# A change to a kernel

A Trainium2 kernel in raw Bass. Each change is traced through the code before it is run; then its result is given, and at the end why.

## The inputs

From the reference program:

~~~python
kernel_name = 'mk_adj_preln_d1_adj_r2_1b1718'
_drawn_inputs = setup_inputs
def setup_inputs(seed: int=0):
    np.random.seed(seed)
    _w = jnp.asarray
    def _rec_inputs():
        import jax
        import jax.numpy as jnp
        _gk = jax.random.key(seed)
        x = -0.0001538 + 1 * jax.random.normal(jax.random.fold_in(_gk, 1), (128, 128, 384), jnp.float32)
        _a = jax.random.bernoulli(jax.random.fold_in(_gk, 2), 0.125, (128, 128, 128))
        _a = jnp.logical_or(_a, jnp.swapaxes(_a, -1, -2))
        _a = jnp.logical_or(_a, jnp.eye(128, dtype=bool))
        adj = _a
        return (x, adj)
    x, adj = _rec_inputs()
    def _L0_gnn_setup():
        import jax, jax.numpy as jnp
        import numpy as np
        B, S, H = (4, 1024, 384)
        NUM_HEADS = 6
        HEAD_SIZE = H // NUM_HEADS
        NEG = -9000000000000000.0
        def _heads(x):
            b, s, _ = x.shape
            return x.reshape(b, s, NUM_HEADS, HEAD_SIZE).transpose(0, 2, 1, 3)
        key = jax.random.key(seed)
        ks = jax.random.split(key, 10)
        seq_inputs = jax.random.normal(ks[0], (B, S, H), dtype=jnp.float32)
        gm = jax.random.randint(ks[1], (B, S, S), 0, 2) > 0
        graph_mask = gm | jnp.eye(S, dtype=bool)[None]
        sc = 1.0 / np.sqrt(H)
        Wq = jax.random.normal(ks[2], (H, H), dtype=jnp.float32) * sc
        bq = jnp.zeros((H,), dtype=jnp.float32)
        Wk = jax.random.normal(ks[3], (H, H), dtype=jnp.float32) * sc
        bk = jnp.zeros((H,), dtype=jnp.float32)
        Wv = jax.random.normal(ks[4], (H, H), dtype=jnp.float32) * sc
        bv = jnp.zeros((H,), dtype=jnp.float32)
        Wf = jax.random.normal(ks[5], (H, H), dtype=jnp.float32) * sc
        bf = jnp.zeros((H,), dtype=jnp.float32)
        return {'seq_inputs': seq_inputs, 'Wq': Wq, 'bq': bq, 'Wk': Wk, 'bk': bk, 'Wv': Wv, 'bv': bv, 'Wf': Wf, 'bf': bf, 'graph_mask': graph_mask}
    _L0_gnn_all = _L0_gnn_setup()
    _L0_gnn_in = {k: v for k, v in _L0_gnn_all.items() if k in ('Wq', 'bq', 'Wk', 'bk', 'Wv', 'bv', 'Wf', 'bf')}
    del _L0_gnn_all
    return {'x': x, 'adj': adj, 'L0_gnn_Wq': _L0_gnn_in['Wq'], 'L0_gnn_bq': _L0_gnn_in['bq'], 'L0_gnn_Wk': _L0_gnn_in['Wk'], 'L0_gnn_bk': _L0_gnn_in['bk'], 'L0_gnn_Wv': _L0_gnn_in['Wv'], 'L0_gnn_bv': _L0_gnn_in['bv'], 'L0_gnn_Wf': _L0_gnn_in['Wf'], 'L0_gnn_bf': _L0_gnn_in['bf']}
def setup_inputs(seed=0):
    import zlib
    import numpy as np
    out = dict(_drawn_inputs(seed))
    spreads = {'L0_gnn_bq': (0.0, 0.8),
     'L0_gnn_bk': (0.0, 0.8),
     'L0_gnn_bv': (0.0, 0.1),
     'L0_gnn_bf': (0.0, 0.1)}
    factors = {}
    for name, (base, spread) in spreads.items():
        noise = np.random.default_rng([zlib.crc32(name.encode()), seed]).standard_normal(out[name].shape)
        drawn = base * np.exp(spread * noise) if base else spread * noise
        out[name] = jnp.asarray(drawn.astype(out[name].dtype))
    for name, factor in factors.items():
        out[name] = (out[name] * factor).astype(out[name].dtype)
    return out
~~~

## The kernel

This version passes the check below. Parts that the changes do not touch are left out, as marked.

~~~python
from contextlib import ExitStack
import concourse.bass as bass
from concourse import mybir
F32 = mybir.dt.float32
F16 = mybir.dt.float16
I32 = mybir.dt.int32
U8 = mybir.dt.uint8
ALU = mybir.AluOpType
ACT = mybir.ActivationFunctionType
AX = mybir.AxisListType
GRAPHS, NODES, FEAT = 128, 128, 384
HEADS, HEAD = 6, 64
PAIRS = HEADS // 2
KT = FEAT // 128
GROUP = 4
COLS = GROUP * NODES
DUOS = GRAPHS // 2
RING = 4
NEG = -9000000000000000.0
EPS = 1e-5
SCALE = 1.0 / HEAD ** 0.5
LOAD, STATS, NORM, TURN, AHEAD, VALUES = 7, 6, 5, 4, 2, 1
CONTEXT, LATE = 2, 3
EXPONENT = 0x7F800000
TOP = 16.0
TINY = 2.0 ** -100
FIRST, LOOP_END = 4, 56
ENDING = DUOS - 2
def graph_attention(nc, x, adj, Wq, bq, Wk, bk, Wv, bv, Wf, bf, out):
    ctx = ExitStack()
    with ctx:
        def sb(name, shape, dt=F32):
            return ctx.enter_context(nc.sbuf_tensor(name, shape, dt))
        def ps(name, shape):
            return ctx.enter_context(nc.psum_tensor(name, shape, F32))
        def sem(name):
            return ctx.enter_context(nc.semaphore(name))
        w_raw = {n: sb(f"w_raw_{n}", [128, KT, FEAT]) for n in "qkvf"}
        w_hi = {n: sb(f"w_hi_{n}", [128, KT, FEAT], F16) for n in "qkvf"}
        w_lo = {n: sb(f"w_lo_{n}", [128, KT, FEAT], F16) for n in "qkvf"}
        qk_bias = sb("qk_bias", [128, 2, PAIRS])
        bv_col = sb("bv_col", [128, KT])
        bv_wide = sb("bv_wide", [128, KT, 128])
        bf_rows = sb("bf_rows", [128, FEAT])
        out_bias = sb("out_bias", [128, FEAT])
        largest = sb("largest", [128, 4])
        largest_bias = sb("largest_bias", [128, 2])
        overall = sb("overall", [4, 1])
        bounded = sb("bounded", [4, 1])
        power = sb("power", [4, 1])
        diagonal = sb("diagonal", [4, 4])
        inverse = sb("inverse", [128, 4])
        w_scale = sb("w_scale", [128, 4])
        step_of = sb("step_of", [128, 4])
        unscale = sb("unscale", [128, 2])
        ident = sb("ident", [128, 128])
        ones = sb("ones", [128, 128])
# ... lines 58 to 85 left out
        y = sb("y", [128, 2, FEAT])
        ps_s = ps("ps_s", [128, 2, 2, 512])
        ps_qk = [ps(f"ps_qk{i}", [128, COLS]) for i in range(2)]
        ps_m = ps("ps_m", [128, 2, 512])
        w_loaded = {n: sem(f"w_loaded_{n}") for n in "qkvf"}
        b_loaded = sem("b_loaded")
        bv_loaded = sem("bv_loaded")
        bf_loaded = sem("bf_loaded")
        w_hi_ready = sem("w_hi_ready")
        w_lo_ready = sem("w_lo_ready")
        scale_step = sem("scale_step")
        largest_ready = sem("largest_ready")
        largest_ps = sem("largest_ps")
        diagonal_ready = sem("diagonal_ready")
        power_ps = sem("power_ps")
        scale_ready = sem("scale_ready")
        unscale_ready = sem("unscale_ready")
        pool_const = sem("pool_const")
        bv_ready = sem("bv_ready")
        ob_ps = sem("ob_ps")
        ob_ready = sem("ob_ready")
        x_loaded = [sem(f"x_loaded{r}") for r in range(RING)]
        xr_loaded = [sem(f"xr_loaded{r}") for r in range(RING)]
        adj_loaded = [sem(f"adj_loaded{p}") for p in range(2)]
        bn_done = sem("bn_done")
# ... lines 111 to 120 left out
        v_ps = sem("v_ps")
        v_hi_ready = sem("v_hi_ready")
        v_ready = sem("v_ready")
# ... lines 124 to 140 left out
        def valid(u):
            return not isinstance(u, int) or 0 <= u < DUOS
        def wait(eng, semaphore, value):
            if not isinstance(value, int) or value > 0:
                eng.wait_ge(semaphore, value)
        def slots(eng, slot, weights=lambda t: None):
            for t in range(-LOAD, FIRST):
                weights(t)
# ... lines 149 to 154 left out
        TILE = [(0, 0), (1, 0), (1, 1), (0, 1), (1, 2), (0, 2)]
# ... lines 156 to 158 left out
        block = ctx.enter_context(nc.Block())
        @block.sync
        def _(sp):
            def load_weight(n, w):
                sp.dma_start(w_raw[n][:, :, :], w.rearrange("(k p) n -> p k n", p=128)).then_inc(w_loaded[n], 16)
            def weights(t):
                column = lambda b: b.rearrange("(k p) -> p k", p=128)
                if t == 1 - LOAD:
                    load_weight("q", Wq)
                    load_weight("k", Wk)
                if t == 2 - LOAD:
                    load_weight("v", Wv)
                    load_weight("f", Wf)
                    with nc.allow_non_contiguous_dma(reason="bias vectors, once"):
                        sp.dma_start(bv_col[:, :], column(bv)).then_inc(bv_loaded, 16)
                        for i, b in enumerate((bq, bk)):
                            sp.dma_start(qk_bias[:, i, :], column(b)).then_inc(b_loaded, 16)
                    sp.dma_start(bf_rows[:, :], bf.rearrange("(a n) -> a n", a=1).to_broadcast([128, FEAT])
                                 ).then_inc(bf_loaded, 16)
            def slot(t, k):
                static = isinstance(t, int)
                if valid(t + LOAD):
                    u, r = t + LOAD, (k + LOAD) % RING
                    if static and t < FIRST:
                        wait(sp, h_ready, u - RING + 1)
                    else:
                        wait(sp, h_lo_ready, t + TURN + 1)
                    sp.dma_start(x_in[:, r, :, :], x_rows[:, bass.ds(2 * u, 2), :]).then_inc(x_loaded[r], 16)
                def store_first():
                    if valid(t - LATE):
                        wait(sp, y_ready, 2 * (t - LATE) + 1)
                        sp.dma_start(out_rows[:, bass.ds(2 * (t - LATE), 1), :].rearrange("n g f -> n (g f)"),
                                     x_res[:, (k - LATE) % RING, 0, :] if static and t - LATE >= ENDING else y[:, 0, :]
                                     ).then_inc(stored[0], 16)
                def turn_h():
                    if valid(t + TURN):
                        u, b = t + TURN, (k + TURN) % 2
                        if static:
                            wait(sp, h_lo_ready, u + 1)
                            wait(sp, v_ps, 2 * t + 2)
                            wait(sp, qk_ps, 3 * t + 6 if t >= 0 else 0)
                        sp.dma_start_transpose(ht[:, ((k + TURN) % RING) // 2, (k + TURN) % 2, :, :].rearrange("p a (g n) -> p (a g) n", g=2),
                                               h_parts[:, b, :, :].rearrange("p a n -> p (a n)")).then_inc(h_turned[b], 16)
                def load_residual():
                    if valid(t):
                        if not static or t >= FIRST:
                            wait(sp, parts_lo, 2 * t - 1)
                        sp.dma_start(x_res[:, k, :, :], x_rows[:, bass.ds(2 * t, 2), :]).then_inc(xr_loaded[k], 16)
                def turn_first():
                    if valid(t - 1):
                        if static:
                            wait(sp, parts_lo, 2 * t - 1)
                        sp.dma_start_transpose(pt[:, (k - 1) % 2, 0, :, :], parts[:, (k - 1) % 2, 0, :, :].rearrange("p a n -> p (a n)")
                                               ).then_inc(turned[(k - 1) % 2][0], 16)
                def store_second():
                    if valid(t - LATE):
                        wait(sp, y_ready, 2 * (t - LATE) + 2)
                        sp.dma_start(out_rows[:, bass.ds(2 * (t - LATE) + 1, 1), :].rearrange("n g f -> n (g f)"),
                                     x_res[:, (k - LATE) % RING, 1, :] if static and t - LATE >= ENDING else y[:, 1, :]
                                     ).then_inc(stored[1], 16)
                def turn_second():
                    if valid(t - 1):
                        if static:
                            wait(sp, parts_lo, 2 * t)
                        sp.dma_start_transpose(pt[:, (k - 1) % 2, 1, :, :], parts[:, (k - 1) % 2, 1, :, :].rearrange("p a n -> p (a n)")
                                               ).then_inc(turned[(k - 1) % 2][1], 16)
# ... lines 225 to 231 left out
                    store_first()
                    turn_h()
                    load_residual()
                    turn_first()
                    store_second()
                    turn_second()
                if k % 2 == 0 and valid(t + 2) and (not static or t >= -2):
                    at = 1 - k // 2
                    wait(sp, mask_ready, t)
                    sp.dma_start(adj_in[:, at, :, :], adj_rows[:, bass.ds(2 * t + GROUP, GROUP), :]
                                 ).then_inc(adj_loaded[at], 16)
            slots(sp, slot, weights)
            for i in range(2):
                sp.wait_ge(stored[i], 16 * DUOS)
        @block.tensor
        def _(pe):
            mm = nc.tensor.matmul
            def split_product(psum, parts_a, parts_b, inc):
                todo = [(a, b, i) for i in range(KT) for a, b in ((0, 0), (0, 1), (1, 0))]
                for n, (a, b, i) in enumerate(todo):
                    last = mm(psum, parts_a[a](i), parts_b[b](i), start=n == 0, stop=n == len(todo) - 1)
                last.then_inc(*inc)
            def output_bias():
                pe.wait_ge(bv_ready, 1)
                pe.wait_ge(w_loaded["f"], 16)
                for i in range(KT):
                    last = mm(ps_s[:, 0, 0, 0:FEAT], bv_wide[:, i, :], w_raw["f"][:, i, :], start=i == 0, stop=i == KT - 1)
                last.then_inc(ob_ps, 1)
            def weights(t):
                if t == -4:
                    pe.wait_ge(largest_ready, 1)
                    nc.tensor.transpose(ps_s[0:4, 0, 1, 0:128], largest[:, :], ident[:, :]).then_inc(largest_ps, 1)
                if t == -3:
                    pe.wait_ge(diagonal_ready, 1)
                    mm(ps_s[:, 0, 1, 128:132], ones[0:4, :], diagonal[:, :], start=True, stop=True).then_inc(power_ps, 1)
                    output_bias()
            pe.wait_ge(pool_const, 6)
            def slot(t, k):
                static = isinstance(t, int)
                def qk_tile(i):
                    if not valid(t + AHEAD):
                        return
                    tile = 3 * (k % 2) + i
                    wn, pair = "qk"[TILE[tile][0]], TILE[tile][1]
                    group, at = 1 - k // 2, slice(pair * 128, (pair + 1) * 128)
                    if k % 2 == 0 and i == 0:
                        for b in range(2):
                            wait(pe, h_turned[b], 8 * (t + AHEAD) + 16)
                    if static and t == -AHEAD and i < 2:
                        wait(pe, w_lo_ready, 1 + i)
                    wait(pe, qk_out, 3 * (t + AHEAD) + i - 1)
                    split_product(ps_qk[(k + i) % 2].rearrange("p (d n) -> p d n", d=2),
                                  [lambda i: w_hi[wn][:, i, at], lambda i: w_lo[wn][:, i, at]],
                                  [lambda i: ht[:, group, :, i, :], lambda i: ht[:, group, :, KT + i, :]], (qk_ps, 1))
                def values(i):
                    u = t + VALUES
                    if not valid(u):
                        return
                    ku = (k + VALUES) % RING
                    if i == 0:
                        wait(pe, ct_lo_ready, t - 2)
                        if static and u == 0:
                            wait(pe, w_lo_ready, 3)
                    else:
                        wait(pe, y_ready, 2 * (t - LATE) + 1)
                    at = slice(i * NODES, (i + 1) * NODES)
                    split_product(ps_m[:, i, 0:FEAT],
                                  [lambda n: ht[:, ku // 2, ku % 2, n, at], lambda n: ht[:, ku // 2, ku % 2, KT + n, at]],
                                  [lambda n: w_hi["v"][:, n, :], lambda n: w_lo["v"][:, n, :]], (v_ps, 1))
                def projection(i):
                    u = t - LATE
                    if not valid(u):
                        return
                    to, b = ps_m[:, 1 - i, 0:FEAT], (k - LATE) % 2
                    if static and u >= ENDING:
                        to = ps_s[:, i, 0, 0:FEAT] if u == ENDING else ps_qk[i][:, 0:FEAT]
                        wait(pe, ct_lo_ready, 2 * u - ENDING + 1 + i)
                    elif i == 0:
                        wait(pe, ct_lo_ready, u + 1)
                        if static and u == 0:
                            wait(pe, w_lo_ready, 4)
                    elif valid(t + VALUES):
                        wait(pe, v_ready, 2 * (t + VALUES) + 1)
                    split_product(to, [lambda n: ct_hi[:, b, i, n, :], lambda n: ct_lo[:, b, i, n, :]],
                                  [lambda n: w_hi["f"][:, n, :], lambda n: w_lo["f"][:, n, :]], (proj_ps, 1))
# ... lines 317 to 371 left out
                if static and t > DUOS:
                    context(0, t - 2, (k - 2) % RING)
                    projection(0)
                    context(1, t - 2, (k - 2) % RING)
                    projection(1)
                    return
                qk_tile(0)
                qk_tile(1)
                projection(0)
                values(0)
                qk_tile(2)
                values(1)
                projection(1)
# ... lines 385 to 387 left out
                context(1, t - CONTEXT, (k - CONTEXT) % RING)
                context(0, t - CONTEXT, (k - CONTEXT) % RING)
            slots(pe, slot, weights)
        @block.scalar
        def _(act):
            activation = nc.scalar.activation
            def upper_weights():
                act.wait_ge(scale_ready, 1)
                for n in "qkvf":
                    i = "qkvf".index(n)
                    activation(w_hi[n][:, :, :], w_raw[n][:, :, :], ACT.Copy, scale=w_scale[:, i:i + 1]
                               ).then_inc(w_hi_ready, 1)
            def weights(t):
                if t == -3:
                    upper_weights()
            def slot(t, k):
                static = isinstance(t, int)
                def qk_upper(i):
                    if not valid(t + AHEAD):
                        return
                    which, pair = TILE[3 * (k % 2) + i]
                    wait(act, qk_ps, 3 * (t + AHEAD) + i + 1)
                    if k % 2 == 0 and i == 0:
                        wait(act, scores_ps, 2 * t)
                    if static and t == -AHEAD and i == 0:
                        wait(act, unscale_ready, 3)
                    activation((q_hi, k_hi)[which][:, 1 - k // 2, pair, :], ps_qk[(k + i) % 2][:, :], ACT.Identity,
                               bias=qk_bias[:, which, pair:pair + 1]).then_inc(qk_hi_ready, 1)
                def v_upper(i):
                    u = t + VALUES
                    if not valid(u):
                        return
                    wait(act, v_ps, 2 * u + 1 + i)
                    wait(act, ct_ps, u - RING + 1)
                    activation(v_hi[:, (k + VALUES) % RING, i, :], ps_m[:, i, 0:FEAT], ACT.Copy).then_inc(v_hi_ready, 1)
                def exponentials(i, odd, u=t - 1, b=(k - 1) % 2):
                    if not valid(u):
                        return
                    if odd == 0:
                        wait(act, max_ready, 2 * u + 1 + i)
                    for hd in range(odd * PAIRS, (odd + 1) * PAIRS):
                        last = activation(s[:, b, i, hd, :], s[:, b, i, hd, :], ACT.Exp,
                                          bias=neg_max[:, b, i, hd:hd + 1], accum_out=sums[:, b, i, hd:hd + 1])
                    if odd == 1:
                        last.then_inc(exp_done, 1)
# ... lines 433 to 449 left out
                def upper_probs(i):
                    u = t - 1
                    if not valid(u):
                        return
                    wait(act, probs_ready, 2 * u + 1 + i)
                    b = (k - 1) % 2
                    wait(act, turned[b][i], 8 * (u - b))
                    activation(parts[:, (k - 1) % 2, i, 0, :], s[:, (k - 1) % 2, i, :, :].rearrange("p h n -> p (h n)"),
                               ACT.Copy).then_inc(parts_hi, 1)
                def norm(i):
                    u, r, b = t + NORM, (k + NORM) % RING, (k + NORM) % 2
                    if not valid(u):
                        return
                    if i == 0:
                        wait(act, norm_ready, u + 1)
                        wait(act, h_lo_ready, u - 1)
                    last = activation(h[:, b, :, i, :], x_in[:, r, i, :].rearrange("p (a n) -> p a n", a=KT), ACT.Relu,
                                      bias=shift[:, b, i, 1:2], scale=rstd[:, b, i, 1:2])
                    if i == 1:
                        last.then_inc(h_ready, 1)
                def upper_h():
                    u, b = t + NORM, (k + NORM) % 2
                    if not valid(u):
                        return
                    wait(act, h_ready, u + 1)
                    wait(act, h_turned[b], 8 * (u - b))
                    activation(h_parts[:, b, 0, :], h[:, b, :, :, :].rearrange("p a g n -> p (a g n)"), ACT.Copy
                               ).then_inc(h_hi_ready, 1)
# ... lines 478 to 487 left out
                    v_upper(0)
                    exponentials(0, 0, t, k % 2)
                    exponentials(0, 1, t, k % 2)
                    v_upper(1)
                    upper_probs(1)
                    return
                upper_context()
                exponentials(0, 0)
                qk_upper(0)
                exponentials(0, 1)
                exponentials(1, 0)
                qk_upper(1)
                exponentials(1, 1)
# ... lines 501 to 510 left out
        def _(dve):
            tt = nc.vector.tensor_tensor
            scalar = nc.vector.tensor_scalar
            def low_weights(names):
                for n in names:
                    i = "qkvf".index(n)
                    dve.wait_ge(w_hi_ready, i + 1)
                    nc.vector.scalar_tensor_tensor(out=w_lo[n][:, :, :], in0=w_raw[n][:, :, :],
                                                   scalar=w_scale[:, i:i + 1], in1=w_hi[n][:, :, :],
                                                   op0=ALU.mult, op1=ALU.subtract).then_inc(w_lo_ready, 1)
            def largest_of(n):
                i = "qkvf".index(n)
                dve.wait_ge(w_loaded[n], 16)
                nc.vector.tensor_reduce(largest[:, "qkvf".index(n):"qkvf".index(n) + 1], w_raw[n][:, :, :], AX.XY, ALU.max,
                                        apply_absolute_value=True).then_inc(scale_step, 1)
            def largest_of_bias():
                dve.wait_ge(b_loaded, 32)
                nc.vector.tensor_reduce(largest_bias[:, :], qk_bias[:, :, :], AX.X, ALU.max,
                                        apply_absolute_value=True).then_inc(scale_step, 1)
                dve.wait_ge(scale_step, 5)
                tt(largest[:, 0:2], largest[:, 0:2], largest_bias[:, :], ALU.max).then_inc(largest_ready, 1)
            def common_power():
                dve.wait_ge(largest_ps, 1)
                nc.vector.tensor_reduce(overall[:, :], ps_s[0:4, 0, 1, 0:128], AX.X, ALU.max).then_inc(scale_step, 1)
                dve.wait_ge(scale_step, 6)
                scalar(bounded[:, :], overall[:, :], TINY, None, ALU.max).then_inc(scale_step, 1)
                dve.wait_ge(scale_step, 7)
                scalar(power[:, :].bitcast(I32), bounded[:, :].bitcast(I32), EXPONENT, None, ALU.bitwise_and
                       ).then_inc(scale_step, 1)
                dve.wait_ge(scale_step, 8)
                tt(diagonal[:, :], ident[0:4, 0:4], power[:, :].to_broadcast([4, 4]), ALU.mult
                   ).then_inc(diagonal_ready, 1)
            def scales():
                dve.wait_ge(power_ps, 1)
                nc.vector.reciprocal(inverse[:, :], ps_s[:, 0, 1, 128:132]).then_inc(scale_step, 1)
                dve.wait_ge(scale_step, 9)
                scalar(w_scale[:, :], inverse[:, :], TOP, None, ALU.mult).then_inc(scale_ready, 1)
                scalar(step_of[:, :], ps_s[:, 0, 1, 128:132], 1.0 / TOP, None, ALU.mult).then_inc(scale_step, 1)
                dve.wait_ge(scale_ready, 1)
                tt(qk_bias[:, :, :], qk_bias[:, :, :], w_scale[:, 0:2].unsqueeze(2).to_broadcast([128, 2, PAIRS]),
                   ALU.mult).then_inc(unscale_ready, 1)
                dve.wait_ge(scale_step, 10)
                scalar(unscale[:, 0:1], step_of[:, 0:1], step_of[:, 1:2], SCALE, ALU.mult, ALU.mult
                       ).then_inc(unscale_ready, 1)
                tt(unscale[:, 1:2], step_of[:, 2:3], step_of[:, 3:4], ALU.mult).then_inc(unscale_ready, 1)
            def output_bias():
                dve.wait_ge(ob_ps, 1)
                dve.wait_ge(bf_loaded, 16)
                tt(out_bias[:, :], ps_s[:, 0, 0, 0:FEAT], bf_rows[:, :], ALU.add).then_inc(ob_ready, 1)
            def weights(t):
                if t == -5:
                    largest_of("q")
                    largest_of("k")
                if t == -4:
                    largest_of("v")
                    largest_of("f")
                    largest_of_bias()
                    common_power()
                    scales()
                if t == -3:
                    low_weights("qk")
                    output_bias()
                if t == -1:
                    low_weights("vf")
            def slot(t, k):
                static = isinstance(t, int)
                def residual(i, u=t - LATE):
                    if not valid(u):
                        return
                    wait(dve, proj_ps, 2 * u + 1 + i)
                    if i == 0:
                        wait(dve, xb_ready, u + 1)
                    if static and u >= ENDING:
                        to = x_res[:, u % RING, i, :]
                        nc.vector.scalar_tensor_tensor(out=to, in0=ps_s[:, i, 0, 0:FEAT] if u == ENDING else ps_qk[i][:, 0:FEAT],
                                                       scalar=unscale[:, 1:2], in1=to, op0=ALU.mult, op1=ALU.add
                                                       ).then_inc(y_ready, 1)
                        return
                    wait(dve, stored[i], 16 * u)
                    ku = u % RING if static else (k - LATE) % RING
                    nc.vector.scalar_tensor_tensor(out=y[:, i, :], in0=ps_m[:, 1 - i, 0:FEAT], scalar=unscale[:, 1:2],
                                                   in1=x_res[:, ku, i, :], op0=ALU.mult, op1=ALU.add
                                                   ).then_inc(y_ready, 1)
                def qk_lower(i):
                    if not valid(t + AHEAD):
                        return
                    which, pair = TILE[3 * (k % 2) + i]
                    wait(dve, qk_hi_ready, 3 * (t + AHEAD) + i + 1)
                    upper = (q_hi, k_hi)[which][:, 1 - k // 2, pair, :]
                    lower = (q_lo, k_lo)[which][:, 1 - k // 2, pair, :]
                    nc.vector.scalar_tensor_tensor(out=lower, in0=ps_qk[(k + i) % 2][:, :],
                                                   scalar=qk_bias[:, which, pair:pair + 1], in1=upper,
                                                   op0=ALU.add, op1=ALU.subtract).then_inc(qk_out, 1)
                def reciprocals(i, u=t - 1, b=(k - 1) % 2):
                    if not valid(u):
                        return
                    wait(dve, exp_done, 2 * u + 1 + i)
                    nc.vector.reciprocal(inv_sums[:, b, i, :], sums[:, b, i, :]).then_inc(inv_ready, 1)
                def masked_scores(i, u, b):
                    if not valid(u):
                        return
                    wait(dve, scores_ps, 2 * u + 1 + i)
                    wait(dve, mask_ready, u + 1)
                    wait(dve, parts_lo, 2 * u - 3 + i)
                    nc.vector.scalar_tensor_tensor(
                        out=s[:, b, i, :, :], in0=ps_s[:, i, :, 0:PAIRS * NODES], scalar=unscale[:, 0:1],
                        in1=mask[:, i:i + 1, :].to_broadcast([128, HEADS, NODES]),
                        op0=ALU.mult, op1=ALU.add).then_inc(masked, 1)
# ... lines 619 to 624 left out
                def spread():
                    u = t + STATS
                    if not valid(u):
                        return
                    r = (k + STATS) % RING
                    wait(dve, x_loaded[r], 4 * (u - r) + 16)
                    wait(dve, norm_ready, u - 1)
                    for i in range(2):
                        nc.vector.bn_stats(stats[:, r % 2, i, :], x_in[:, r, i, :]).then_inc(bn_done, 1)
                def spread_done():
                    if valid(t + STATS):
                        wait(dve, bn_done, 2 * (t + STATS) + 2)
                def mean_and_variance():
                    if not valid(t + STATS):
                        return
                    b = (k + STATS) % 2
                    for i in range(2):
                        nc.vector.bn_aggr(moments[:, b, i, :], stats[:, b, i, :]).then_inc(moments_ready, 1)
# ... lines 643 to 648 left out
                def lower_context():
                    u = t - LATE
                    if not valid(u):
                        return
                    b = (k - LATE) % 2
                    wait(dve, ct_hi_ready, u + 1)
                    tt(ct_lo[:, b, :, :, :].rearrange("p g a n -> p g (a n)"), ps_m[:, :, 0:FEAT],
                       ct_hi[:, b, :, :, :].rearrange("p g a n -> p g (a n)"), ALU.subtract).then_inc(ct_lo_ready, 1)
                def lower_probs(i):
                    u = t - 1
                    if not valid(u):
                        return
                    wait(dve, parts_hi, 2 * u + 1 + i)
                    tt(parts[:, (k - 1) % 2, i, 1, :], s[:, (k - 1) % 2, i, :, :].rearrange("p h n -> p (h n)"),
                       parts[:, (k - 1) % 2, i, 0, :],
                       ALU.subtract).then_inc(parts_lo, 1)
                def lower_v(i):
                    u = t + VALUES
                    if not valid(u):
                        return
                    wait(dve, v_hi_ready, 2 * u + 1 + i)
                    tt(v_lo[:, (k + VALUES) % RING, i, :], ps_m[:, i, 0:FEAT], v_hi[:, (k + VALUES) % RING, i, :],
                       ALU.subtract).then_inc(v_ready, 1)
# ... lines 672 to 715 left out
                    maxima(1, t, now)
                    reciprocals(0, t, now)
                    residual(0)
                    lower_probs(1)
                    residual(1)
                    return
                masked_scores(1, t - 1, last)
                lower_context()
                maxima(1, t - 1, last)
                qk_lower(0)
                reciprocals(0)
                spread()
                spread_done()
# ... lines 729 to 742 left out
        def _(pool):
            nc.gpsimd.memset(ident[:, :], 0.0).then_inc(pool_const, 1)
            nc.gpsimd.memset(ones[:, :], 1.0).then_inc(pool_const, 1)
            nc.gpsimd.memset(minus_half[:, :], -0.5).then_inc(pool_const, 1)
            nc.gpsimd.memset(minus_one[:, :], -1.0).then_inc(pool_const, 1)
            nc.gpsimd.memset(eps[:, :], EPS).then_inc(pool_const, 1)
            pool.wait_ge(pool_const, 5)
            nc.gpsimd.affine_select(out=ident[:, :], in_=ident[:, :], compare_op=ALU.not_equal, fill=1.0, base=0,
                                    pattern=[[-1, 128]], channel_multiplier=1).then_inc(pool_const, 1)
            pool.wait_ge(pool_const, 6)
            def weights(t):
                if t == -4:
                    pool.wait_ge(bv_loaded, 16)
                    nc.gpsimd.tensor_copy(bv_wide[:, :, :], bv_col[:, :].unsqueeze(2).to_broadcast([128, KT, 128])
                                          ).then_inc(bv_ready, 1)
            def slot(t, k):
                static = isinstance(t, int)
                def factors():
                    u, b = t + STATS, (k + STATS) % 2
                    if not valid(u):
                        return
                    wait(pool, h_ready, u - 1)
                    wait(pool, moments_ready, 2 * u + 2)
                    nc.gpsimd.tensor_tensor(rstd[:, b, :, 0:1], moments[:, b, :, 1:2],
                                            eps[:, :].unsqueeze(1).to_broadcast([128, 2, 1]), ALU.add
                                            ).then_inc(rstd_step, 1)
                    nc.gpsimd.tensor_tensor(shift[:, b, :, 0:1], moments[:, b, :, 0:1],
                                            minus_one[:, :].unsqueeze(1).to_broadcast([128, 2, 1]), ALU.mult
                                            ).then_inc(rstd_step, 1)
                    wait(pool, rstd_step, 3 * u + 2)
                    nc.gpsimd.tensor_tensor(rstd[:, b, :, 1:2], rstd[:, b, :, 0:1],
                                            minus_half[:, :].unsqueeze(1).to_broadcast([128, 2, 1]), ALU.pow
                                            ).then_inc(rstd_step, 1)
                    wait(pool, rstd_step, 3 * u + 3)
                    nc.gpsimd.tensor_tensor(shift[:, b, :, 1:2], shift[:, b, :, 0:1], rstd[:, b, :, 1:2], ALU.mult
                                            ).then_inc(norm_ready, 1)
# ... lines 779 to 788 left out
                def lower_h(u, b):
                    if not valid(u):
                        return
                    wait(pool, h_hi_ready, u + 1)
                    nc.gpsimd.tensor_tensor(h_parts[:, b, 1, :], h[:, b, :, :, :].rearrange("p a g n -> p (a g n)"),
                                            h_parts[:, b, 0, :], ALU.subtract).then_inc(h_lo_ready, 1)
                def biased_x():
# ... lines 796 to 798 left out
                    if static and u == 0:
                        pool.wait_ge(ob_ready, 1)
                    wait(pool, xr_loaded[r], 4 * (u - r) + 16)
                    nc.gpsimd.tensor_tensor(x_res[:, r, :, :], x_res[:, r, :, :],
                                            out_bias[:, :].unsqueeze(1).to_broadcast([128, 2, FEAT]), ALU.add
                                            ).then_inc(xb_ready, 1)
                def normalised(i):
                    u, b = t - 1, (k - 1) % 2
                    if not valid(u):
                        return
                    wait(pool, inv_ready, 2 * u + 1 + i)
                    nc.gpsimd.tensor_tensor(s[:, b, i, :, :], s[:, b, i, :, :],
                                            inv_sums[:, b, i, :].unsqueeze(2).to_broadcast([128, HEADS, NODES]),
                                            ALU.mult).then_inc(probs_ready, 1)
                if static and t < -1:
                    lower_h(t + TURN + 1, (k + TURN + 1) % 2)
                if static and t >= ENDING:
                    wait_for_mask()
                    mask_of()
                    normalised(0)
                    normalised(1)
# ... lines 820 to 830 left out
_INS = ["x", "adj"] + [f"L0_gnn_{n}" for n in ("Wq", "bq", "Wk", "bk", "Wv", "bv", "Wf", "bf")]
def kernel(**inputs):
# ... lines 833 to 838 left out
    for name in _INS:
        a = _np.ascontiguousarray(inputs[name])
        arrays[f"in_{name}"] = a
        args.append(nc.dram_tensor(f"in_{name}", a.shape, _mybir.dt.from_np(a.dtype), kind="ExternalInput").ap())
    shape = inputs["x"].shape
    args.append(nc.dram_tensor("out_0", shape, _mybir.dt.float32, kind="ExternalOutput").ap())
# ... lines 845 to 848 left out
~~~

## The check

Each version is built for the chip and then run in the instruction-level simulator with its race detector on. The run must end, and the outputs must be finite and agree with the reference within bounds. A version can fail by a data race, a semaphore race, a deadlock, NaN or inf, wrong values, a read of memory that it has not written, or a refusal by the build. The simulator fills memory that was never written with NaN and refuses most reads of bytes that still belong to an earlier tile.

## Change 1, to the kernel above

~~~diff
--- before.py
+++ after.py
@@ -39,16 +39,17 @@
         w_hi = {n: sb(f"w_hi_{n}", [128, KT, FEAT], F16) for n in "qkvf"}
         w_lo = {n: sb(f"w_lo_{n}", [128, KT, FEAT], F16) for n in "qkvf"}
         qk_bias = sb("qk_bias", [128, 2, PAIRS])
+        bias_rows = sb("bias_rows", [3 * KT, 128])
         bv_col = sb("bv_col", [128, KT])
         bv_wide = sb("bv_wide", [128, KT, 128])
         bf_rows = sb("bf_rows", [128, FEAT])
         out_bias = sb("out_bias", [128, FEAT])
         largest = sb("largest", [128, 4])
         largest_bias = sb("largest_bias", [128, 2])
-        overall = sb("overall", [4, 1])
-        bounded = sb("bounded", [4, 1])
-        power = sb("power", [4, 1])
-        diagonal = sb("diagonal", [4, 4])
+        overall = sb("overall", [2, 2])
+        bounded = sb("bounded", [2, 2])
+        power = sb("power", [2, 2])
+        diagonal = sb("diagonal", [2, 2, 2])
         inverse = sb("inverse", [128, 4])
         w_scale = sb("w_scale", [128, 4])
         step_of = sb("step_of", [128, 4])
@@ -89,7 +90,6 @@
         ps_m = ps("ps_m", [128, 2, 512])
         w_loaded = {n: sem(f"w_loaded_{n}") for n in "qkvf"}
         b_loaded = sem("b_loaded")
-        bv_loaded = sem("bv_loaded")
         bf_loaded = sem("bf_loaded")
         w_hi_ready = sem("w_hi_ready")
         w_lo_ready = sem("w_lo_ready")
@@ -101,6 +101,8 @@
         scale_ready = sem("scale_ready")
         unscale_ready = sem("unscale_ready")
         pool_const = sem("pool_const")
+        bias_ps = sem("bias_ps")
+        bv_turned = sem("bv_turned")
         bv_ready = sem("bv_ready")
         ob_ps = sem("ob_ps")
         ob_ready = sem("ob_ready")
@@ -162,28 +164,22 @@
             def load_weight(n, w):
                 sp.dma_start(w_raw[n][:, :, :], w.rearrange("(k p) n -> p k n", p=128)).then_inc(w_loaded[n], 16)
             def weights(t):
-                column = lambda b: b.rearrange("(k p) -> p k", p=128)
-                if t == 1 - LOAD:
+                if t == 2 - LOAD:
                     load_weight("q", Wq)
                     load_weight("k", Wk)
-                if t == 2 - LOAD:
-                    load_weight("v", Wv)
-                    load_weight("f", Wf)
-                    with nc.allow_non_contiguous_dma(reason="bias vectors, once"):
-                        sp.dma_start(bv_col[:, :], column(bv)).then_inc(bv_loaded, 16)
-                        for i, b in enumerate((bq, bk)):
-                            sp.dma_start(qk_bias[:, i, :], column(b)).then_inc(b_loaded, 16)
-                    sp.dma_start(bf_rows[:, :], bf.rearrange("(a n) -> a n", a=1).to_broadcast([128, FEAT])
-                                 ).then_inc(bf_loaded, 16)
             def slot(t, k):
                 static = isinstance(t, int)
-                if valid(t + LOAD):
+                def load_x():
+                    if not valid(t + LOAD):
+                        return
                     u, r = t + LOAD, (k + LOAD) % RING
                     if static and t < FIRST:
                         wait(sp, h_ready, u - RING + 1)
                     else:
                         wait(sp, h_lo_ready, t + TURN + 1)
                     sp.dma_start(x_in[:, r, :, :], x_rows[:, bass.ds(2 * u, 2), :]).then_inc(x_loaded[r], 16)
+                if not static or t != 1 - TURN:
+                    load_x()
                 def store_first():
                     if valid(t - LATE):
                         wait(sp, y_ready, 2 * (t - LATE) + 1)
@@ -235,6 +231,12 @@
                     turn_first()
                     store_second()
                     turn_second()
+                if static and t == 1 - TURN:
+                    load_weight("v", Wv)
+                    load_weight("f", Wf)
+                    load_x()
+                    sp.dma_start(bf_rows[:, :], bf.rearrange("(a n) -> a n", a=1).to_broadcast([128, FEAT])
+                                 ).then_inc(bf_loaded, 16)
                 if k % 2 == 0 and valid(t + 2) and (not static or t >= -2):
                     at = 1 - k // 2
                     wait(sp, mask_ready, t)
@@ -257,14 +259,21 @@
                 for i in range(KT):
                     last = mm(ps_s[:, 0, 0, 0:FEAT], bv_wide[:, i, :], w_raw["f"][:, i, :], start=i == 0, stop=i == KT - 1)
                 last.then_inc(ob_ps, 1)
+            def turn_bias():
+                pe.wait_ge(b_loaded, 48)
+                nc.tensor.transpose(ps_s[:, 1, 0, 0:3 * KT], bias_rows[:, :], ident[0:3 * KT, 0:3 * KT]).then_inc(bias_ps, 1)
+            def turn_largest(c):
+                pe.wait_ge(largest_ready, 2 * c + 1)
+                nc.tensor.transpose(ps_s[0:2, c, 1, 0:128], largest[:, 2 * c:2 * c + 2], ident[:, :]).then_inc(largest_ps, 1)
+            def spread_power(c):
+                pe.wait_ge(diagonal_ready, c + 1)
+                mm(ps_s[:, c, 1, 128:130], ones[0:2, :], diagonal[:, c, :], start=True, stop=True).then_inc(power_ps, 1)
             def weights(t):
                 if t == -4:
-                    pe.wait_ge(largest_ready, 1)
-                    nc.tensor.transpose(ps_s[0:4, 0, 1, 0:128], largest[:, :], ident[:, :]).then_inc(largest_ps, 1)
+                    turn_bias()
+                    turn_largest(0)
                 if t == -3:
-                    pe.wait_ge(diagonal_ready, 1)
-                    mm(ps_s[:, 0, 1, 128:132], ones[0:4, :], diagonal[:, :], start=True, stop=True).then_inc(power_ps, 1)
-                    output_bias()
+                    spread_power(0)
             pe.wait_ge(pool_const, 6)
             def slot(t, k):
                 static = isinstance(t, int)
@@ -375,6 +384,16 @@
                     context(1, t - 2, (k - 2) % RING)
                     projection(1)
                     return
+                if static and t == -1:
+                    qk_tile(0)
+                    turn_largest(1)
+                    qk_tile(1)
+                    spread_power(1)
+                    qk_tile(2)
+                    output_bias()
+                    values(0)
+                    values(1)
+                    return
                 qk_tile(0)
                 qk_tile(1)
                 projection(0)
@@ -391,15 +410,17 @@
         @block.scalar
         def _(act):
             activation = nc.scalar.activation
-            def upper_weights():
-                act.wait_ge(scale_ready, 1)
-                for n in "qkvf":
-                    i = "qkvf".index(n)
-                    activation(w_hi[n][:, :, :], w_raw[n][:, :, :], ACT.Copy, scale=w_scale[:, i:i + 1]
-                               ).then_inc(w_hi_ready, 1)
+            for i, b in enumerate((bq, bk, bv)):
+                act.dma_start(bias_rows[i * KT:(i + 1) * KT, :], b.rearrange("(k p) -> k p", p=128)).then_inc(b_loaded, 16)
+            def upper_weight(n):
+                i = "qkvf".index(n)
+                act.wait_ge(scale_ready, i // 2 + 1)
+                activation(w_hi[n][:, :, :], w_raw[n][:, :, :], ACT.Copy, scale=w_scale[:, i:i + 1]
+                           ).then_inc(w_hi_ready, 1)
             def weights(t):
                 if t == -3:
-                    upper_weights()
+                    upper_weight("q")
+                    upper_weight("k")
             def slot(t, k):
                 static = isinstance(t, int)
                 def qk_upper(i):
@@ -410,7 +431,7 @@
                     if k % 2 == 0 and i == 0:
                         wait(act, scores_ps, 2 * t)
                     if static and t == -AHEAD and i == 0:
-                        wait(act, unscale_ready, 3)
+                        wait(act, unscale_ready, 2)
                     activation((q_hi, k_hi)[which][:, 1 - k // 2, pair, :], ps_qk[(k + i) % 2][:, :], ACT.Identity,
                                bias=qk_bias[:, which, pair:pair + 1]).then_inc(qk_hi_ready, 1)
                 def v_upper(i):
@@ -490,6 +511,18 @@
                     exponentials(0, 1, t, k % 2)
                     v_upper(1)
                     upper_probs(1)
+                    return
+                if static and t == -1:
+                    qk_upper(0)
+                    qk_upper(1)
+                    upper_weight("v")
+                    qk_upper(2)
+                    norm(0)
+                    v_upper(0)
+                    norm(1)
+                    v_upper(1)
+                    upper_h()
+                    upper_weight("f")
                     return
                 upper_context()
                 exponentials(0, 0)
@@ -521,57 +554,60 @@
             def largest_of(n):
                 i = "qkvf".index(n)
                 dve.wait_ge(w_loaded[n], 16)
-                nc.vector.tensor_reduce(largest[:, "qkvf".index(n):"qkvf".index(n) + 1], w_raw[n][:, :, :], AX.XY, ALU.max,
-                                        apply_absolute_value=True).then_inc(scale_step, 1)
+                nc.vector.tensor_reduce(largest[:, i:i + 1], w_raw[n][:, :, :], AX.XY, ALU.max,
+                                        apply_absolute_value=True).then_inc(largest_ready if n in "vf" else scale_step, 1)
             def largest_of_bias():
-                dve.wait_ge(b_loaded, 32)
-                nc.vector.tensor_reduce(largest_bias[:, :], qk_bias[:, :, :], AX.X, ALU.max,
-                                        apply_absolute_value=True).then_inc(scale_step, 1)
-                dve.wait_ge(scale_step, 5)
+                dve.wait_ge(bias_ps, 1)
+                nc.vector.tensor_copy(bv_col[:, :], ps_s[:, 1, 0, 2 * KT:3 * KT]).then_inc(bv_turned, 1)
+                nc.vector.tensor_reduce(largest_bias[:, :], ps_s[:, 1, 0, 0:2 * KT].rearrange("p (a k) -> p a k", a=2), AX.X,
+                                        ALU.max, apply_absolute_value=True).then_inc(scale_step, 1)
+                dve.wait_ge(scale_step, 3)
                 tt(largest[:, 0:2], largest[:, 0:2], largest_bias[:, :], ALU.max).then_inc(largest_ready, 1)
-            def common_power():
-                dve.wait_ge(largest_ps, 1)
-                nc.vector.tensor_reduce(overall[:, :], ps_s[0:4, 0, 1, 0:128], AX.X, ALU.max).then_inc(scale_step, 1)
-                dve.wait_ge(scale_step, 6)
-                scalar(bounded[:, :], overall[:, :], TINY, None, ALU.max).then_inc(scale_step, 1)
-                dve.wait_ge(scale_step, 7)
-                scalar(power[:, :].bitcast(I32), bounded[:, :].bitcast(I32), EXPONENT, None, ALU.bitwise_and
+            def common_power(c, steps):
+                dve.wait_ge(largest_ps, c + 1)
+                nc.vector.tensor_reduce(overall[:, c:c + 1], ps_s[0:2, c, 1, 0:128], AX.X, ALU.max).then_inc(scale_step, 1)
+                dve.wait_ge(scale_step, steps + 1)
+                scalar(bounded[:, c:c + 1], overall[:, c:c + 1], TINY, None, ALU.max).then_inc(scale_step, 1)
+                dve.wait_ge(scale_step, steps + 2)
+                scalar(power[:, c:c + 1].bitcast(I32), bounded[:, c:c + 1].bitcast(I32), EXPONENT, None, ALU.bitwise_and
                        ).then_inc(scale_step, 1)
+                dve.wait_ge(scale_step, steps + 3)
+                tt(diagonal[:, c, :], ident[0:2, 0:2], power[:, c:c + 1].to_broadcast([2, 2]), ALU.mult
+                   ).then_inc(diagonal_ready, 1)
+            def scales(c, steps):
+                at = slice(2 * c, 2 * c + 2)
+                dve.wait_ge(power_ps, c + 1)
+                nc.vector.reciprocal(inverse[:, at], ps_s[:, c, 1, 128:130]).then_inc(scale_step, 1)
+                dve.wait_ge(scale_step, steps + 4)
+                scalar(w_scale[:, at], inverse[:, at], TOP, None, ALU.mult).then_inc(scale_ready, 1)
+                scalar(step_of[:, at], ps_s[:, c, 1, 128:130], 1.0 / TOP, None, ALU.mult).then_inc(scale_step, 1)
+            def scales_qk():
+                scales(0, 3)
+                dve.wait_ge(scale_ready, 1)
+                tt(qk_bias[:, :, :], ps_s[:, 1, 0, 0:2 * KT].rearrange("p (a k) -> p a k", a=2),
+                   w_scale[:, 0:2].unsqueeze(2).to_broadcast([128, 2, PAIRS]), ALU.mult).then_inc(unscale_ready, 1)
                 dve.wait_ge(scale_step, 8)
-                tt(diagonal[:, :], ident[0:4, 0:4], power[:, :].to_broadcast([4, 4]), ALU.mult
-                   ).then_inc(diagonal_ready, 1)
-            def scales():
-                dve.wait_ge(power_ps, 1)
-                nc.vector.reciprocal(inverse[:, :], ps_s[:, 0, 1, 128:132]).then_inc(scale_step, 1)
-                dve.wait_ge(scale_step, 9)
-                scalar(w_scale[:, :], inverse[:, :], TOP, None, ALU.mult).then_inc(scale_ready, 1)
-                scalar(step_of[:, :], ps_s[:, 0, 1, 128:132], 1.0 / TOP, None, ALU.mult).then_inc(scale_step, 1)
-                dve.wait_ge(scale_ready, 1)
-                tt(qk_bias[:, :, :], qk_bias[:, :, :], w_scale[:, 0:2].unsqueeze(2).to_broadcast([128, 2, PAIRS]),
-                   ALU.mult).then_inc(unscale_ready, 1)
-                dve.wait_ge(scale_step, 10)
                 scalar(unscale[:, 0:1], step_of[:, 0:1], step_of[:, 1:2], SCALE, ALU.mult, ALU.mult
                        ).then_inc(unscale_ready, 1)
+            def scales_vf():
+                scales(1, 8)
+                dve.wait_ge(scale_step, 13)
                 tt(unscale[:, 1:2], step_of[:, 2:3], step_of[:, 3:4], ALU.mult).then_inc(unscale_ready, 1)
             def output_bias():
                 dve.wait_ge(ob_ps, 1)
                 dve.wait_ge(bf_loaded, 16)
                 tt(out_bias[:, :], ps_s[:, 0, 0, 0:FEAT], bf_rows[:, :], ALU.add).then_inc(ob_ready, 1)
             def weights(t):
-                if t == -5:
+                if t == -4:
                     largest_of("q")
                     largest_of("k")
-                if t == -4:
-                    largest_of("v")
-                    largest_of("f")
                     largest_of_bias()
-                    common_power()
-                    scales()
+                    common_power(0, 3)
+                    scales_qk()
                 if t == -3:
                     low_weights("qk")
-                    output_bias()
-                if t == -1:
-                    low_weights("vf")
+                if t == 0:
+                    low_weights("f")
             def slot(t, k):
                 static = isinstance(t, int)
                 def residual(i, u=t - LATE):
@@ -718,6 +754,30 @@
                     residual(0)
                     lower_probs(1)
                     residual(1)
+                    return
+                if static and t == -2:
+                    qk_lower(0)
+                    largest_of("v")
+                    qk_lower(1)
+                    largest_of("f")
+                    qk_lower(2)
+                    spread()
+                    spread_done()
+                    mean_and_variance()
+                    return
+                if static and t == -1:
+                    common_power(1, 8)
+                    qk_lower(0)
+                    scales_vf()
+                    spread()
+                    spread_done()
+                    mean_and_variance()
+                    qk_lower(1)
+                    low_weights("v")
+                    qk_lower(2)
+                    output_bias()
+                    lower_v(0)
+                    lower_v(1)
                     return
                 masked_scores(1, t - 1, last)
                 lower_context()
@@ -751,8 +811,8 @@
                                     pattern=[[-1, 128]], channel_multiplier=1).then_inc(pool_const, 1)
             pool.wait_ge(pool_const, 6)
             def weights(t):
-                if t == -4:
-                    pool.wait_ge(bv_loaded, 16)
+                if t == -2:
+                    pool.wait_ge(bv_turned, 1)
                     nc.gpsimd.tensor_copy(bv_wide[:, :, :], bv_col[:, :].unsqueeze(2).to_broadcast([128, KT, 128])
                                           ).then_inc(bv_ready, 1)
             def slot(t, k):
@@ -810,6 +870,10 @@
                     nc.gpsimd.tensor_tensor(s[:, b, i, :, :], s[:, b, i, :, :],
                                             inv_sums[:, b, i, :].unsqueeze(2).to_broadcast([128, HEADS, NODES]),
                                             ALU.mult).then_inc(probs_ready, 1)
+                if static and t == -1 - TURN:
+                    factors()
+                    lower_h(0, 0)
+                    return
                 if static and t < -1:
                     lower_h(t + TURN + 1, (k + TURN + 1) % 2)
                 if static and t >= ENDING:
~~~

### Trace

1. Hunks in order.
- Buffers: new `bias_rows` [9,128]; `overall`, `bounded`, `power` become [2,2], `diagonal` [2,2,2].
- Semaphores: `bv_loaded` goes; `bias_ps` and `bv_turned` come.
- sync: Wq, Wk load at t=-5; Wv, Wf, the x load of that slot and bf at the end of slot t=-3; the column loads of biases go.
- PE: `turn_bias` (ps_s bank (1,0)), `turn_largest(c)` and `spread_power(c)` (bank (c,1)); a special slot t=-1 with `output_bias` (bank (0,0)) and both `values` last.
- ACT: three bias DMAs; `upper_weight(n)` split; wait on `unscale_ready` 2; a special slot t=-1.
- DVE: the scale chain split into qk and vf; special slots t=-2 and t=-1; `low_weights("f")` at t=0.
- Pool: `bv_wide` at t=-2; slot t=-5 runs `factors()` before `lower_h(0, 0)`.

2. Bias path. Three ACT DMAs of three rows each write all nine rows, and `pe.wait_ge(b_loaded, 48)` asks for the full total of three increments of 16. The transpose [9,128] to [128,9] uses `ident[0:9,0:9]`, written before `pool_const` 6. DVE waits `bias_ps` 1, copies columns 6:9 to `bv_col`, and reduces columns 0:6. The new `qk_bias` write reads one PSUM operand and one SBUF operand, which is legal. Its readers on ACT wait `unscale_ready` 2, a count reached after the `qk_bias` write (1) and `unscale[:, 0:1]` (2). Pool waits `bv_turned` 1. Closed.

3. Counts of `scale_step`. q, k give 2, the bias reduction 3, matching `wait_ge(scale_step, 3)`. `common_power(0, 3)` gives 4, 5, 6 with waits 4, 5, 6. `scales(0, 3)` gives 7 (wait 7), then 8 (wait 8). The second chain gives 9, 10, 11, then 12 and 13, with waits at each. All increments are DVE's. `largest_ready` is 1 after the qk maximum, 2 after v, 3 after f; `turn_largest(1)` waits 2*1+1 = 3. `scale_ready` is 1 then 2; v and f wait for i // 2 + 1 = 2. These agree.

4. Shapes of the power product: `ones[0:2, :]` against `diagonal[:, c, :]` [2,2] gives [128,2], written to columns 128:130 and read there. Both chains cover `inverse`, `w_scale` and `step_of` columns 0:2 and 2:4. No unwritten byte is read. `unscale[:, 1:2]` is first read by `residual` at t=3, behind `proj_ps`; PE issued that projection after `w_lo_ready` 4, a later DVE increment than the write. Closed.

5. Is there a cycle in slot -1? PE: tile 0 waits `qk_out` 2, `turn_largest(1)` waits 3 from DVE's slot -2, tile 1 waits `qk_out` 3, `spread_power(1)` waits `diagonal_ready` 2, first in DVE's slot -1. DVE's `scales_vf` then gets `power_ps` 2. PE tile 2 waits `qk_out` 4, from `qk_lower(0)`, before any wait on tile 2. ACT's `upper_weight("v")` waits `scale_ready` 2, already issued by then; DVE's `low_weights("v")` waits `w_hi_ready` 3; PE's `values(0)` waits `w_lo_ready` 3. `output_bias` gets `bv_ready` from Pool's slot -2. No circle.

6. sync slot -3: `turn_h` for duo 1 needs `h_lo_ready` 2. Pool slot -5 runs factors for duo 1 (moments 4, DVE slot -5, no wait on duo 0's low half), then `lower_h(0, 0)`; k is 3 there and (3+5)%2 = 0, the same buffer. The delayed x load is u=4, waits `h_ready` 1, and its reader `spread` at t=-2 waits `x_loaded`. Closed.

7. ps_s banks against the first scores. `output_bias` on DVE reads bank (0,0) late in slot -1. In PE's printed slot 0 order, tile 2 waits `qk_out` 3*2+2-1 = 7, which is `qk_lower(0)` of DVE slot 0, after `output_bias`. The position of `scores` falls in lines left out; if it follows tile 2, banks (0,0), (0,1), (1,0), (1,1) are all protected.

8. ps_m bank 0: who orders its second use? PE slot -1 ends with `values(0)`, `values(1)` for duo 0. Readers of `ps_m[:, 0, 0:FEAT]` are ACT `v_upper(0)` and DVE `lower_v(0)`. ACT's new order is `qk_upper(2)`, `norm(0)`, `v_upper(0)`. DVE's new order is `qk_lower(2)`, `output_bias()`, `lower_v(0)`, `lower_v(1)`.
PE slot 0 has printed order `qk_tile(0)`, `qk_tile(1)`, `projection(0)`, `values(0)`. Tile 0 waits `qk_out` 5 and tile 1 waits `qk_out` 6. Increments 1 to 3 come from DVE slot -2, 4 to 6 from slot -1, so 6 is `qk_lower(2)` of slot -1. `projection(0)` has u=-3 and does nothing. `values(0)` has u=1: `wait(pe, ct_lo_ready, t - 2)` is a wait for -2, which `wait` drops, and the `w_lo_ready` wait is only for u == 0. Its first matmul then overwrites `ps_m[:, 0, 0:FEAT]`.

9. Does another wait on that route cover it? Tile 0 at k=0 waits `h_turned[b]` 32, for duos 2 and 3; sync turns duo 3 in slot -1 with `wait(sp, v_ps, 2 * t + 2)` = 0 and `h_lo_ready` 4, neither implying `lower_v(0)` or `v_upper(0)`. `qk_out` 6 implies ACT's `qk_upper(2)`, which is before `v_upper(0)`. DVE's `qk_lower(2)` precedes `lower_v(0)`. In the printed lines the wait on `v_ready` stands only in `projection` (u ≥ 0, thus t ≥ 3). So nothing printed orders the read of duo 0's values with the write of duo 1's. On the old path the generic DVE order decided this, in lines left out; the new order places the readers after the last increment that PE awaits.

10. `values(1)` of slot 0: it follows tile 2, whose `qk_out` 7 is after `lower_v(1)`, which itself waited `v_hi_ready` 2. Bank 1 is ordered; only bank 0 is exposed. The Trainium skill's PSUM page warns that a TensorE write and a ScalarE or VectorE read of one bank and quadrant at once is a collision, and that independent engines need a semaphore between them.

11. Could `values(0)` be slow enough to hide it? PE has `values(1)` and two tiles between, so the times may usually work out, but DVE's `output_bias` also waits `bf_loaded` before `lower_v(0)`, and no semaphore bounds that delay. The detector looks for ordering, not luck.

12. Weighing. Scale chains, counts, shapes and the start-up waits hold. The unordered overwrite of ps_m bank 0 in slot 0 by `values(0)`, against `v_upper(0)` and `lower_v(0)` of slot -1, is the one fault found. A data race should be reported first; the remaining doubt is an unseen wait in the omitted PE lines.

Verdict before the run: it fails with a data race (chance of passing: 22 in 100).

### Result

The version failed with a data race.

~~~text
PsumBankConflict: PSUM bank conflict (core 0): PE WRITE(ps_m) and the earlier Activation READ(ps_m) both use PSUM bank 6, partitions 0-31, and nothing orders them: the earlier instruction is Activation instruction #26 and engine PE is only synchronized with Activation instructions through #24.
Prior Instruction I-3009 : ACT Activation wait:S[v_ps]>=1 out=[dt.float16@v_hi_set:[[3072, 128], [1, 384]]] in=[dt.float32@ps_m_set:[[1024, 128], [1, 384]], 0, 1, 0] func=ActivationFunctionType.Copy  update:S[v_hi_ready]++1
Current Instruction I-559 :  PE Matmult out=[dt.float32@ps_m_set:[[1024, 128], [1, 384]]] in=[dt.float16@w_hi_v_set:[[1152, 128], [1, 384]], dt.float16@ht_set+1536:[[6144, 128], [1, 128]]] start_tensor_calc=True stop_tensor_calc=False tile_size=(128, 128) tile_position=(0, 0) 
~~~

## Trying a fix

Steps 8 and 9 found this fault. The message's `PE WRITE(ps_m)` I-559 is the first matmul of slot 0's `values(0)`; I-3009, Activation instruction #26, is `v_upper(0)` of duo 0. PE is synchronized only through #24. A wait on `v_ready` 1 orders both readers.

~~~diff
--- before.py
+++ after.py
@@ -302,4 +302,6 @@
                         if static and u == 0:
                             wait(pe, w_lo_ready, 3)
+                        if static and u == 1:
+                            wait(pe, v_ready, 1)
                     else:
                         wait(pe, y_ready, 2 * (t - LATE) + 1)
~~~

`v_ready` 1 comes from `lower_v(0)` of duo 0, which waited `v_hi_ready` 1, so both reads of the bank precede the overwrite. No circle arises: `lower_v(0)` needs only PE's slot -1 products, `bf_loaded` and earlier work. Bank 1 keeps `qk_out` 7. Duos 2 and 3 rest on the unchanged generic slots, likely still ordered by `qk_out`. A second fault in left-out lines, such as the place of the scores, is the remaining risk, and a modest one. Chance of passing: 83 in 100.

The patched version passed the check.

The run confirms that the added wait ends the reported conflict without a deadlock; the patched version was not run on a chip. It cures the fault: count 1 is the least `v_ready` count that covers both readers of bank 0, so only the unsafe overlap of `values(0)` with them is lost, and no part of the change. The run also reported no conflict for the values of duos 2 and 3; that `qk_out` is what orders them stays a guess at left-out lines.

## Why change 1 failed

The rule is that a PE write to a PSUM bank needs a semaphore order after another engine's earlier reads of that bank in the same 32-partition quadrants, as the Trainium skill's PSUM page has it. Before the change, the generic DVE slot likely put `lower_v(0)` before a `qk_lower` that PE awaits; those lines are left out.

A chip does not arbitrate: overlap raises `PSUM_COLLISION`, and a write that comes too early replaces duo 0's values. No chip run was made.

The trace in hindsight. The verdict was right, and for the real cause; steps 8 and 9 decide it, and they hold. One remark in step 5 is too strong: when ACT reaches `upper_weight("v")`, `scale_ready` 2 need not be issued, since it needs `spread_power(1)`, which PE issues after tile 1. ACT may wait there, but DVE's `scales_vf` does not depend on it, so the finding of no circle holds, and the patched version ran to its end.

The result settles the doubt in step 12: no wait in the omitted PE lines orders the ACT read before this write. Step 7's placing of `scores` and step 9's remark on the old path rest on left-out lines. Step 9's claim that the `v_ready` wait stands only in `projection` holds for the printed lines. The message does not name the DVE half of the race in step 8; the code shows it. The trace named no second fault, and the run of the patched version showed none.

To carry over. When a change reorders consumers on ACT or DVE, recheck each PSUM buffer that PE later overwrites: find the increments that PE awaits before the write and see whether every reader comes before one of them, directly or through other waits. Count waits that the helper drops for values of zero or less as absent.
